# A change to a kernel

A Trainium2 kernel in Tile. Each change is traced through the code before it is run; then its result is given, and at the end why.

## The inputs

From the reference program:

~~~python
kernel_name = 'mk_xattn_ffn_d4_seqx_r8_c1eb67'
~~~

The reference program's inputs, by name, type and shape:

~~~text
x: float32 [4, 256, 256]
ctx_2048: float32 [4, 1601, 256]
pos_BxS2: int32 [4, 1601]
itok_BxS_4096_4607: int32 [4, 256]
L0_xattn_W_qkv: float32 [768, 256]
L0_xattn_W_o: float32 [256, 256]
L0_xattn_beta_q: float32 []
L0_xattn_beta_k: float32 []
L0_xattn_gate: float32 []
L0_xattn_log_tau: float32 []
L0_ffn_W1: float32 [8, 256, 512]
L0_ffn_b1: float32 [8, 512]
L0_ffn_W2: float32 [8, 512, 512]
L0_ffn_b2: float32 [8, 512]
L0_ffn_W3: float32 [8, 512, 256]
L0_ffn_b3: float32 [8, 256]
L0_ffn_Wg: float32 [256, 8]
L0_ffn_bg: float32 [8]
L1_xattn_Wq: float32 [2048, 256]
L1_xattn_Wk: float32 [512, 256]
L1_xattn_Wv: float32 [512, 256]
L1_xattn_Wo: float32 [256, 2048]
L1_xattn_q_norm_w: float32 [128]
L1_xattn_k_norm_w: float32 [128]
L1_ffn_weight: float32 [256, 256]
L1_ffn_scale_weight: float32 [256]
L1_ffn_bias: float32 [256]
L2_xattn_q_w: float32 [256, 256]
L2_xattn_q_b: float32 [256]
L2_xattn_k_w: float32 [256, 256]
L2_xattn_k_b: float32 [256]
L2_xattn_v_w: float32 [256, 256]
L2_xattn_v_b: float32 [256]
L2_xattn_k_img_w: float32 [256, 256]
L2_xattn_k_img_b: float32 [256]
L2_xattn_v_img_w: float32 [256, 256]
L2_xattn_v_img_b: float32 [256]
L2_xattn_o_w: float32 [256, 256]
L2_xattn_o_b: float32 [256]
L2_xattn_norm_q_w: float32 [256]
L2_xattn_norm_k_w: float32 [256]
L2_xattn_norm_k_img_w: float32 [256]
L2_ffn_Wg: float32 [256, 8]
L2_ffn_W1: float32 [8, 256, 352]
L2_ffn_W3: float32 [8, 256, 352]
L2_ffn_W2: float32 [8, 352, 256]
L2_ffn_sw1: float32 [256, 352]
L2_ffn_sw3: float32 [256, 352]
L2_ffn_sw2: float32 [352, 256]
L3_xattn_Wq: float32 [256, 2048]
L3_xattn_Wk: float32 [256, 512]
L3_xattn_Wv: float32 [256, 512]
L3_xattn_Wo: float32 [2048, 256]
L3_xattn_q_norm_w: float32 [128]
L3_xattn_k_norm_w: float32 [128]
L3_ffn_w_gate: float32 [256, 8]
L3_ffn_w_gate_up: float32 [8, 256, 256]
L3_ffn_w_down: float32 [8, 128, 256]
L3_ffn_w_sh_gate_up: float32 [256, 1024]
L3_ffn_w_sh_down: float32 [512, 256]
~~~

## The kernel

This version passes the check below. Parts that the changes do not touch are left out, as marked.

~~~python
import math
from contextlib import ExitStack, contextmanager
from itertools import chain
import concourse.bass as bass
import concourse.tile as tile
from concourse import mybir
from concourse._compat import with_exitstack
from concourse.masks import make_identity, make_upper_triangular
F32 = mybir.dt.float32
I32 = mybir.dt.int32
AF = mybir.ActivationFunctionType
ALU = mybir.AluOpType
AX = mybir.AxisListType
P = 128
B = 4
S = 256
D = 256
NC_ = 2
NJ = B * S // P
# ... lines 20 to 22 left out
E = 8
# ... lines 24 to 43 left out
def kernel_body(ctx: ExitStack, tc: tile.TileContext, A, out: bass.AP):
# ... lines 45 to 48 left out
    def ps_tile(shape, tag):
        return pools["ps"].tile(shape, F32, tag=tag, name=tag, bufs=pools[tag])
    def ps_sc():
        return ps_tile([P, 2, 512], "sc")
    def ps_tr():
        return ps_tile([P, 512], "tr")
    def ps_acc():
        return ps_tile([P, 512], "acc")
    def small(shape, tag, bufs=4):
        return sm.tile(shape, F32, tag=tag, name=tag, bufs=bufs)
    @contextmanager
    def rings(n, x=2, **banks):
        pools.update(banks or dict(sc=2, tr=2, acc=2))
        with ExitStack() as st:
            for k, bufs, space in (("w", n, "SB"), ("c", 1, "SB"), ("x", x, "SB"), ("ps", 2, bass.MemoryType.PSUM)):
                if bufs:
                    pools[k] = st.enter_context(
                        tc.tile_pool(name=k + "pool", bufs=bufs, space=getattr(bass.MemoryType, space))
                    )
            yield
# ... lines 69 to 79 left out
    def load_x(j):
        nc.sync.dma_start(X[j], A["x"][j * P : (j + 1) * P, :])
# ... lines 82 to 88 left out
    nc.gpsimd.iota(revi, [[-1, E]], base=E, channel_multiplier=0, allow_small_or_imprecise_dtypes=True)
    cst = pp.tile([P, 72], F32, tag="cst", name="cst")
    nc.sync.dma_start(cst, A["consts"])
# ... lines 92 to 96 left out
    def layernorm(nat=None):
        halves = []
        for hf in range(2):
            xt = pools["x"].tile([P, NC_, 512], F32, tag="xlnT", name="xlnT", bufs=2)
            for pr in range(2):
                ps = ps_tr()
# ... lines 103 to 120 left out
    def load_ctxT(b):
        t = pools["c"].tile([P, NC_, NCTX], F32, tag="ctxT", name="ctxT")
        nc.sync.dma_start(t, A["ctxT"][b])
# ... lines 124 to 129 left out
        ps = ps_acc()
# ... lines 131 to 133 left out
                nc.tensor.matmul(pv[:, j, :], xtok(xT, j, c), wg[:, c, :], start=(c == 0), stop=(c == NC_ - 1))
        lg = pool.tile([P, NJ, E], F32, tag="lg", name="lg")
        if bias is None:
            nc.vector.tensor_copy(lg, pv)
        else:
            nc.vector.tensor_tensor(lg, pv, bias.unsqueeze(1).to_broadcast([P, NJ, E]), ALU.add)
        mx = small([P, NJ], "rt_mx")
        nc.vector.tensor_reduce(mx, lg, AX.X, ALU.max)
        nc.vector.tensor_tensor(lg, lg, bc(mx, E), ALU.subtract)
        nc.scalar.activation(lg, lg, AF.Exp)
        s = small([P, NJ], "rt_s")
        nc.vector.tensor_reduce(s, lg, AX.X, ALU.add)
        nc.vector.reciprocal(s, s)
        pr = pool.tile([P, NJ, E], F32, tag="probs", name="probs")
        nc.vector.tensor_tensor(pr, lg, bc(s, E), ALU.mult)
        return pr
    def first_max(pool, p, tag):
        mx = small([P, NJ], tag + "_m")
        nc.vector.tensor_reduce(mx, p, AX.X, ALU.max)
        oh = pool.tile([P, NJ, E], F32, tag=tag, name=tag)
        nc.vector.tensor_tensor(oh, p, bc(mx, E), ALU.is_equal)
        nc.vector.tensor_tensor(oh, oh, revi.unsqueeze(1).to_broadcast([P, NJ, E]), ALU.mult)
        w = small([P, NJ], tag + "_w")
        nc.vector.tensor_reduce(w, oh, AX.X, ALU.max)
        nc.vector.tensor_tensor(oh, oh, bc(w, E), ALU.is_equal)
        return mx, oh
    def top2(pool, p):
        m1, o1 = first_max(pool, p, "oh1")
        rest = pool.tile([P, NJ, E], F32, tag="rest", name="rest")
        nc.vector.scalar_tensor_tensor(
            rest.rearrange("p j e -> p (j e)"), o1.rearrange("p j e -> p (j e)"), -2.0,
            p.rearrange("p j e -> p (j e)"), ALU.mult, ALU.add,
        )
        m2, o2 = first_max(pool, rest, "oh2")
        nc.vector.tensor_tensor(o1, o1, o2, ALU.add)
# ... lines 169 to 175 stand in the diff
        def load():
            src = A["l3a_wkv"].rearrange("p (c h v o) -> p v c h o", c=NC_, h=KVH, v=2)
            for v in range(2):
                for c in range(NC_):
                    nc.sync.dma_start(wkv[:, v, c].rearrange("p (h o) -> p h o", h=KVH), src[:, v, c])
        def project(b, k, v):
            o, n = CH[k]
            ps = ps_tile([P, 512], "kv")
            for c in range(NC_):
                nc.tensor.matmul(ps[:n], ctxT(b)[:, c, o : o + n], wkv[:, v, c, :], start=(c == 0), stop=(c == NC_ - 1))
            t = pool.tile([P, KVH, HD], F32, tag="kv3", name="kv3", bufs=8)
            nc.scalar.copy(t[:n].rearrange("p h o -> p (h o)"), ps[:n])
            return t
        def keys(b, k):
            n = CH[k][1]
            t = project(b, k, 0)
            sq = pool.tile([P, HD], F32, tag="sq3", name="sq3", bufs=1)
            ss = small([P, KVH], "ss3")
            for h in range(KVH):
                nc.scalar.activation(sq[:n], t[:n, h], AF.Square, scale=HD**-0.5, accum_out=ss[:n, h : h + 1])
            nc.gpsimd.tensor_scalar_add(ss[:n], ss[:n], 1e-6)
            nc.gpsimd.tensor_tensor(ss[:n], ss[:n], mhalf[:n, 0:KVH], ALU.pow)
            nc.gpsimd.tensor_tensor(t[:n], t[:n], ss[:n].unsqueeze(2).to_broadcast([n, KVH, HD]), ALU.mult)
            return t
        def values(b, k):
            n = CH[k][1]
            t = project(b, k, 1)
            nc.sync.dma_start(VD[b][:, 0:n, k, :].rearrange("h p d -> p h d"), t[:n])
        def turn(b, k, t, st):
            n = CH[k][1]
            g0, g1 = next(g for g in GROUPS if k < g[1])
            tr = ps_tr().rearrange("p (h k) -> p h k", h=KVH)
            for h in range(KVH):
                nc.tensor.transpose(tr[:, h, :n], t[:n, h], ident[:n, :n])
            i = (k - g0) * 32
            if n == P:
                nc.scalar.copy(st[:, :, :, i : i + 32], tr.rearrange("p h (r i) -> p h r i", r=4))
            else:
                for r in range(-(-n // 32)):
                    m = min(32, n - 32 * r)
                    nc.scalar.copy(st[:, :, r, i : i + m], tr[:, :, r * 32 : r * 32 + m])
            if k == g1 - 1:
                for h in range(KVH):
                    nc.sync.dma_start(
                        KD[b][h, :, :, g0 * 32 : g1 * 32], st[:, h, :, 0 : (g1 - g0) * 32]
                    )
        def parts():
            st, before = None, []
            for b in range(B):
                for k in range(EARLY[b]):
                    t = keys(b, k)
                    yield
                    if len(before) == 2:
                        turn(*before.pop(0))
                        yield
                    values(b, k)
                    yield
                    if k in [g[0] for g in GROUPS]:
                        st = pool.tile([P, KVH, 4, 160], F32, tag="kt3", name="kt3", bufs=3)
                        if k == GROUPS[-1][0]:
                            nc.gpsimd.memset(st[:, :, 2:4, 128:160], 0.0)
                    before.append((b, k, t, st))
            for v in before:
                turn(*v)
                yield
        return load, parts()
    def topk_attention(sending, KD, VD):
        ET = mybir.EngineType
        ch = chunks(NCTX)
        full = NCTX // P
        rounds = -(-TOPK0 // 8)
        PIECES = [(0, 512), (512, 512), (1024, 512), (1536, NCTX - 1536)]
        with (
            tc.tile_pool(name="l0a", bufs=2) as pool,
            tc.tile_pool(name="l0a1", bufs=1) as one,
            tc.manual_schedule(engines={ET.PE, ET.Activation, ET.DVE}),
        ):
            w = one.tile([P, 1024], F32, tag="w", name="w")
            nc.sync.dma_start(w, A["l0a_w"])
# ... lines 255 to 257 left out
            nc.sync.dma_start(sc4, A["l0a_s"].partition_broadcast(P))
            state = {}
            def fetch(b):
                t = pool.tile([P, NC_, NCTX], F32, tag="ctxT", name="ctxT", bufs=3)
                for o, n in PIECES if b == 0 else [(0, NCTX)]:
                    nc.sync.dma_start(t[:, :, o : o + n], A["ctxT"][b][:, :, o : o + n])
                if b == 0:
                    load_early()
                cn = pool.tile([P, len(ch), D], F32, tag="cn", name="cn")
                nc.sync.dma_start(
                    cn[:, 0:full, :], A["ctx"][b, 0 : full * P, :].rearrange("(c p) d -> p c d", p=P)
                )
                nc.sync.dma_start(cn[0 : NCTX - full * P, full, :], A["ctx"][b, full * P :, :])
                state[b] = dict(ctxT=t, cn=cn)
            load_early, early = keys_values_early(pool, one, lambda b: state[b]["ctxT"], KD, VD)
            fetch(0)
            for j in range(2, NJ):
                load_x(j)
            fetch(1)
# ... lines 277 to 294 left out
            def normed(b):
# ... lines 296 to 311 left out
                def queries():
                    ps = ps_tr()
# ... lines 314 to 316 left out
                            nc.tensor.transpose(pv[:, c, tt * P : (tt + 1) * P], xl[:, c * P : (c + 1) * P], ident)
                    xT = pool.tile([P, NC_, S], F32, tag="xT", name="xT", bufs=1)
                    nc.scalar.copy(xT, pv)
                    yield
                    ps = ps_acc()
                    pv = ps.rearrange("p (c t) -> p c t", c=NC_)
                    for oc in range(NC_):
                        for ic in range(NC_):
                            nc.tensor.matmul(
                                pv[:, oc, :], wq[:, ic, oc * P : (oc + 1) * P], xT[:, ic, :],
                                start=(ic == 0), stop=(ic == NC_ - 1),
                            )
                    QT = pool.tile([P, NC_, S], F32, tag="QT", name="QT")
                    nc.scalar.activation(QT, pv, AF.Copy, scale=coef)
                    state[b]["QT"] = QT
                    yield
                return stats, scale, queries
            def scores(i):
                b, tt = divmod(i, 2)
                sc = pool.tile([P, NCTX], F32, tag="sc", name="sc", bufs=3)
                for o, n in PIECES:
                    st = ps_tile([P, 512], "s1")
                    for c in range(NC_):
                        nc.tensor.matmul(
                            st[:, :n], state[b]["QT"][:, c, tt * P : (tt + 1) * P],
                            state[b]["ctxT"][:, c, o : o + n], start=(c == 0), stop=(c == NC_ - 1),
                        )
                    nc.scalar.copy(sc[:, o : o + n], st[:, :n])
                    if o + n == NCTX:
                        state["sc", i] = sc
                    yield
            def use(i):
                b, tt = divmod(i, 2)
                pe, cn = state["pe", i], state[b]["cn"]
                PT = pool.tile([P, len(ch), P], F32, tag="PT", name="PT")
# ... lines 352 to 365 stand in the diff
                        nc.tensor.matmul(
                            ps[:, c * P : (c + 1) * P], cn[:n, k, c * P : (c + 1) * P], PT[:n, k, :],
                            start=(k == 0), stop=(k == len(ch) - 1),
                        )
                OT = pool.tile([P, NC_ * P], F32, tag="OT", name="OT")
                nc.scalar.copy(OT, ps[:, 0:S])
                yield
                ps = ps_acc()
                for c in range(NC_):
                    nc.tensor.matmul(
                        ps[:, :D], OT[:, c * P : (c + 1) * P], wo[:, c, :], start=(c == 0), stop=(c == NC_ - 1)
                    )
                state["out", i] = ps
                yield
            def finish(i):
                nc.vector.scalar_tensor_tensor(
                    X[i], state.pop(("out", i))[:, :D], state["s", i], X[i], ALU.mult, ALU.add
                )
            stats, scale, queries = normed(0)
            stats()
            coefficient()
# ... lines 387 to 393 stand in the diff
                while made < upto:
                    next(early)
                    made += 1
            for i in range(NJ):
                b, tt = divmod(i, 2)
                if tt == 0 and b and b + 1 < B:
                    fetch(b + 1)
                if tt == 0 and b + 1 < B:
                    stats, scale, queries = normed(b + 1)
                    stats()
                sc = state["sc", i]
                m8 = small([P, rounds, 8], "m8", 2)
                work = pool.tile([P, NCTX], F32, tag="work", name="work", bufs=1)
                pe = pool.tile([P, NCTX], F32, tag="pe", name="pe")
                state["pe", i] = pe
                src = sc
                todo.get((i, -1), lambda: None)()
                if i in (1, 2):
                    blank(i - 1)
                base, goal = made, goals[i]
                own = iter(())
                if tt == 0 and b + 1 < B:
                    own = queries()
                if i + 1 < NJ:
                    own = chain(own, scores(i + 1))
                for q in range(rounds):
                    nc.vector.max(m8[:, q, :], src)
                    if q < rounds - 1:
                        nc.vector.match_replace(work, m8[:, q, :], src, LOWEST)
                        src = work
                    if q == 4 and i:
                        finish(i - 1)
                    if q:
                        todo.get((i, q), lambda: None)()
                    if q == 0:
                        nm = small([P, 1], "nm")
                        nc.vector.tensor_scalar_mul(nm, m8[:, 0, 0:1], -1.0)
# ... lines 431 to 445 stand in the diff
                nc.vector.scalar_tensor_tensor(pe, sc, thr, pe, ALU.is_ge, ALU.mult, accum_out=s)
                nc.vector.reciprocal(s, s)
                state["s", i] = s
            for _ in use(NJ - 1):
                pass
            finish(NJ - 1)
        r["last"] = batch(B - 1)
        return r
    ROOM = B * S
    ROW = D + 4
    MORE = (2 * ROOM - E) // P
    def sort_constants(pool):
        def table(shape, pattern, base, tag):
            t = pool.tile(shape, F32, tag=tag, name=tag)
            nc.gpsimd.iota(t, pattern, base=base, channel_multiplier=0, allow_small_or_imprecise_dtypes=True)
            return t
        k = dict(
            before=table([P, E], [[ROOM, E]], -1, "k_before"),
            first=table([P, E], [[ROOM, E]], P, "k_first"),
            step=table([P, E - 1], [[P, E - 1]], P, "k_step"),
            expert=table([P, E], [[1, E]], 0, "k_expert"),
            more=table([P, MORE], [[1, MORE]], 0, "k_more"),
            tri8=table([P, E, E], [[1, E], [-1, E]], 0, "k_tri8"),
        )
        nc.vector.tensor_scalar(k["tri8"], k["tri8"], 0.0, 1.0, ALU.is_ge, ALU.mult)
        k["tri"] = pool.tile([P, P], F32, tag="k_tri", name="k_tri")
        make_upper_triangular(nc, k["tri"], val=1.0, diag=True)
        k["ones"] = pool.tile([P, P], F32, tag="k_ones", name="k_ones")
        nc.gpsimd.memset(k["ones"], 1.0)
        return k
    def send_to_experts(pool, k, XS):
        wg = pool.tile([P, NC_, E], F32, tag="wg", name="wg")
        nc.sync.dma_start(wg, A["l0f_wg"])
        bg = pool.tile([P, E], F32, tag="bg", name="bg")
        nc.sync.dma_start(bg, A["l0f_bg"].partition_broadcast(P))
        z = pool.tile([P, ROW], F32, tag="empty", name="empty")
        nc.gpsimd.memset(z, 0.0)
        nc.gpsimd.iota(
            z[:, D : D + 1], [[0, 1]], base=B * S, channel_multiplier=1, allow_small_or_imprecise_dtypes=True
        )
        def blank(h):
            for o in range(h * 4 * ROOM, (h + 1) * 4 * ROOM, ROOM):
                n = ROOM if o + 2 * ROOM <= XS.shape[0] else XS.shape[0] - o
                nc.sync.dma_start(
                    XS[o : o + n, :].rearrange("(r p) d -> p r d", p=P), z.unsqueeze(1).to_broadcast([P, n // P, ROW])
# ... lines 491 to 496 left out
        def batch(b):
# ... lines 498 to 513 left out
            def logits():
                v["nat"] = []
                for i, j in enumerate(js):
                    mv, rstd = v["st"][i]
                    xl = pool.tile([P, ROW], F32, tag="nat", name="nat", bufs=4)
                    nc.vector.tensor_scalar(xl[:, 0:D], X[j], mv[:, 0:1], rstd, ALU.subtract, ALU.mult)
                    nc.gpsimd.iota(
                        xl[:, D : D + 1], [[0, 1]], base=j * P, channel_multiplier=1,
# ... lines 522 to 524 left out
                ps = ps_tr()
# ... lines 526 to 555 left out
            def ranks():
# ... lines 557 to 565 left out
                _, o2 = best(rest, m2, "r_o2")
# ... lines 567 to 582 left out
                )
                nx = small([P, E], "r_next", 2)
                nc.vector.tensor_tensor(nx, cum[:, 1, :], both[:, 1, :], ALU.add)
                r["cum"] = nx
                nc.vector.tensor_tensor(r["comb"][:, 2 * b : 2 * b + 2, :], both, p, ALU.mult)
                nc.vector.tensor_tensor(m1, m1, m2, ALU.subtract)
                for i, xl in enumerate(v["nat"]):
                    for q, val in enumerate((w1, m2, m1)):
                        nc.gpsimd.tensor_copy(xl[:, D + 1 + q : D + 2 + q], val[:, i : i + 1])
                v["o"] = (o1, o2)
            def send():
                at = t3("r_at")
                nc.vector.tensor_tensor(at, v["rk"], k["before"].unsqueeze(1).to_broadcast([P, 2, E]), ALU.add)
                f = small([P, 2, 2], "r_f", 2)
                for c, oh in enumerate(v["o"]):
                    nc.vector.tensor_tensor(oh, oh, at, ALU.mult)
                    nc.vector.tensor_reduce(f[:, c, :], oh, AX.X, ALU.add)
                nc.vector.tensor_copy(r["row"][:, b], f)
                for c in range(2):
                    for i in range(2):
                        ins = nc.gpsimd.indirect_dma_start(
                            XS[:, :], bass.IndirectOffsetOnAxis(ap=r["row"][:, b, c, i : i + 1], axis=0),
                            v["nat"][i], None,
                        ).ins
                        tc.declare_no_dep(ins, group="rows", reason="no two tokens have the same row of an expert")
                        tc.add_to_no_dep_group("rows", ins)
            return stats, logits, exps, ranks, send
        return r, batch, blank
    def sparse_moe(r, k, XS, XD, tabs):
        ET = mybir.EngineType
        NT = E + MORE
        with (
            tc.tile_pool(name="l0w", bufs=1) as wpool,
            tc.tile_pool(name="l0f", bufs=2) as pool,
            tc.tile_pool(name="l0f1", bufs=1) as one,
# ... lines 618 to 629 stand in the diff
            ps = ps_acc()
            nc.tensor.matmul(ps[:, 0:E], k["ones"], r["cum"], start=True, stop=True)
            cnt = small([P, E], "d_cnt", 1)
            nc.vector.tensor_copy(cnt, ps[:, 0:E])
            over = small([P, E, E - 1], "d_over", 1)
            nc.vector.tensor_tensor(
                over, cnt.unsqueeze(2).to_broadcast([P, E, E - 1]),
                k["step"].unsqueeze(1).to_broadcast([P, E, E - 1]), ALU.is_gt,
            )
            nc.vector.tensor_reduce(cnt, over, AX.X, ALU.add)
            upto = small([P, E], "d_upto", 1)
            t8 = small([P, E, E], "d_t8", 1)
            nc.vector.tensor_tensor(t8, k["tri8"], cnt.unsqueeze(1).to_broadcast([P, E, E]), ALU.mult)
            nc.vector.tensor_reduce(upto, t8, AX.X, ALU.add)
            oh = one.tile([P, MORE, E], F32, tag="d_oh", name="d_oh")
            g = one.tile([P, MORE, E], F32, tag="d_g", name="d_g")
            wide = [P, MORE, E]
            more = k["more"].unsqueeze(2).to_broadcast(wide)
            nc.vector.tensor_tensor(oh, more, upto.unsqueeze(1).to_broadcast(wide), ALU.is_ge)
            ex = small([P, MORE], "d_ex", 1)
            nc.vector.tensor_reduce(ex, oh, AX.X, ALU.add)
            nc.vector.tensor_tensor(
                oh, k["expert"].unsqueeze(1).to_broadcast(wide), ex.unsqueeze(2).to_broadcast(wide), ALU.is_equal
            )
            nc.vector.tensor_tensor(cnt, cnt, upto, ALU.subtract)
            nc.vector.scalar_tensor_tensor(cnt, cnt, float(P), k["first"], ALU.mult, ALU.add)
            nc.vector.scalar_tensor_tensor(
                g, more, float(P), cnt.unsqueeze(1).to_broadcast(wide), ALU.mult, ALU.add
            )
            nc.vector.tensor_tensor(g, g, oh, ALU.mult)
            row = small([P, MORE], "d_row", 1)
            nc.vector.tensor_reduce(row, g, AX.X, ALU.add)
            none = small([P, MORE], "d_none", 1)
            nc.vector.tensor_scalar(none, ex, E - 0.5, float(E * ROOM), ALU.is_gt, ALU.mult)
            nc.vector.tensor_tensor(row, row, none, ALU.add)
            nc.vector.tensor_scalar(ex, ex, E - 1.0, 4096.0, ALU.min, ALU.mult)
            ix = one.tile([P, 2, MORE], I32, tag="d_ix", name="d_ix")
            nc.vector.tensor_copy(ix[:, 0, :], row)
            nc.vector.tensor_copy(ix[:, 1, :], ex)
            def registers(engine, which, top):
                return nc.values_load_multi_w_load_instructions(
# ... lines 671 to 676 stand in the diff
            bias = one.tile([P, 2, MORE, 4], F32, tag="d_b", name="d_b")
            for layer in range(2):
                t4 = pool.tile([P, 1024], F32, tag="wd1024", name="d_t4", bufs=1)[:, 0 : MORE * 4 * E]
                t4 = t4.rearrange("p (d c e) -> p d c e", d=MORE, c=4)
                nc.vector.tensor_tensor(
                    t4, oh.unsqueeze(2).to_broadcast([P, MORE, 4, E]),
                    b12[:, layer].rearrange("p e c -> p c e").unsqueeze(1).to_broadcast([P, MORE, 4, E]), ALU.mult,
                )
                nc.vector.tensor_reduce(bias[:, layer], t4, AX.X, ALU.add)
            for h in range(2):
                cT = one.tile([E, 4 * P], F32, tag="cT", name="cT")
                tr = ps_tr()
                for q in range(4):
                    nc.tensor.transpose(tr[0:E, q * P : (q + 1) * P], r["comb"][:, h * 4 + q, :], ident)
                nc.scalar.copy(cT, tr[0:E, :])
                for q in range(4):
                    ps = ps_acc()
                    nc.tensor.matmul(ps[:, 0:D], cT[:, q * P : (q + 1) * P], b3, start=True, stop=True)
# ... lines 695 to 709 stand in the diff
                    nc.tensor.transpose(tr[:, c * P : (c + 1) * P], tiles[t]["x"][:, c * P : (c + 1) * P], ident)
                xT = pool.tile([P, NC_, P], F32, tag="xsT", name="xsT")
                nc.vector.tensor_copy(xT, tr[:, 0:D].rearrange("p (c t) -> p c t", c=NC_))
                tiles[t]["h"] = xT
            def weights(t, n):
                o, size = ((0, 1024), (1024, 2048))[n]
                if t < E:
                    w = W[:, t * 4096 + o : t * 4096 + o + size]
                else:
                    w = pool.tile([P, size], F32, tag=f"wd{size}", name=f"wd{size}", bufs=n + 1)
                    nc.vector.tensor_copy(w, W[:, bass.ds(at_dve[t - E] + o, size)])
                tiles[t]["w", n] = w.rearrange("p (c h) -> p c h", h=512)
            def layer(t, n):
                v = tiles[t]
                h, wt = v["h"], v["w", n]
                kc = wt.shape[1]
                ps = ps_acc()
                for hc in range(4):
                    for q in range(kc):
                        nc.tensor.matmul(
                            ps[:, hc * P : (hc + 1) * P], wt[:, q, hc * P : (hc + 1) * P], h[:, q, :],
                            start=(q == 0), stop=(q == kc - 1),
                        )
                nx = pool.tile([P, 4, P], F32, tag=f"h{n}", name=f"h{n}")
                for hc in range(4):
                    b = b12[:, n, t, hc : hc + 1] if t < E else bias[:, n, t - E, hc : hc + 1]
                    nc.scalar.activation(nx[:, hc, :], ps[:, hc * P : (hc + 1) * P], AF.Gelu, bias=b)
                v["h"] = nx
            def last(t):
                v = tiles[t]
                ps = ps_acc()
                for q in range(4):
                    if t < E:
                        o = t * 4096 + 3072 + q * D
                        w3 = W[:, o : o + D]
                    else:
                        w3 = W[:, bass.ds(at_pe[t - E] + (3072 + q * D), D)]
                    nc.tensor.matmul(ps[:, 0:D], v["h"][:, q, :], w3, start=(q == 0), stop=(q == 3))
                y = pool.tile([P, D], F32, tag="y", name="y", bufs=3)
                nc.vector.tensor_scalar(y, ps[:, 0:D], v["g"], 1.0, ALU.mult, ALU.mult)
                nc.gpsimd.indirect_dma_start(
                    XD[:, :], bass.IndirectOffsetOnAxis(ap=v["to"], axis=0), y, None, compute_op=ALU.add
                )
            def weigh(t):
                v = tiles[t]
                x = v["x"]
                v["to"] = small([P, 1], "y_to", 4).bitcast(I32)
                nc.vector.tensor_copy(v["to"], x[:, D : D + 1])
                g = small([P, 1], "y_g")
                w1 = float(E - t) if t < E else first[:, t - E : t - E + 1]
# ... lines 760 to 767 stand in the diff
                if t + 4 < NT:
                    fetch(t + 4)
                if t + 1 < NT:
                    turn(t + 1)
                if t < NT:
                    layer(t, 0)
                if t >= 2:
                    last(t - 2)
                if t < NT:
                    weigh(t)
                    weights(t, 1)
                if t + 1 < NT:
                    weights(t + 1, 0)
                if 1 <= t <= NT:
                    layer(t - 1, 1)
                if t >= 1:
                    next(angles, None)
            for _ in angles:
                pass
            for j in range(NJ):
                nc.sync.dma_start(X[j], XD[j * P : (j + 1) * P, :])
    def rope_tables(pool, tabs):
        nch = tabs[0].shape[1] - S // P
        nw = pool.tile([P, 2, HD], F32, tag="rt_nw", name="rt_nw", bufs=1)
        nc.sync.dma_start(nw, A["l1a_nw"].partition_broadcast(P))
        nc.vector.tensor_scalar_mul(nw[:, 0, :], nw[:, 0, :], HD**-0.5)
        def angle(b, c0, m, pf):
            r = pool.tile([P, m * 64], F32, tag="ang_r", name="ang_r", bufs=2)
            q = pool.tile([P, m * 64], F32, tag="ang_q", name="ang_q", bufs=2)
            nc.vector.tensor_tensor(
                r.rearrange("p (c f) -> p c f", c=m),
                pf[:, c0 : c0 + m].unsqueeze(2).to_broadcast([P, m, 64]),
                invf.unsqueeze(1).to_broadcast([P, m, 64]), ALU.mult,
            )
# ... lines 802 to 810 left out
        def products(b, c0, m, r, q):
            sin, cos = (v.rearrange("p (c f) -> p c f", c=m) for v in (r, q))
            for w, m, at in ((nw[:, 1, :], m, c0), (nw[:, 0, :], S // P, nch)):
                if at == nch and c0:
# ... lines 815 to 826 left out
        for b in range(B):
            pi = pool.tile([P, nch], I32, tag="pos_i", name="pos_i", bufs=2)
            nc.sync.dma_start(pi, A["pos"][b])
            pf = pool.tile([P, nch], F32, tag="pos_f", name="pos_f", bufs=2)
            yield
            nc.vector.tensor_copy(pf, pi)
            for c0 in range(0, nch, 3):
                m = min(3, nch - c0)
                waiting.append((b, c0, m, *angle(b, c0, m, pf)))
                yield
# ... lines 837 to 841 left out
    def gqa(xT, key, tabs=None, early=None):
# ... lines 843 to 846 left out
        W = nch * 32
        lens = [sum(max(0, min(32, n - 32 * r)) for _, n in ch) for r in range(4)]
# ... lines 849 to 852 left out
        with (
            tc.tile_pool(name=key, bufs=2) as pool,
            tc.tile_pool(name=key + "1", bufs=1) as one,
            tc.manual_schedule(engines={ET.PE, ET.Activation, ET.DVE, ET.Pool}),
        ):
            if not rope:
                nw = one.tile([P, 2, HD], F32, tag="nw", name="nw")
                nc.sync.dma_start(nw, A[key + "_nw"].partition_broadcast(P))
# ... lines 861 to 864 left out
            for i in range(3):
                t = ps_tile([P, 512], f"sc{i}")
                nc.vector.memset(t[64:P, lens[3] : W], LOWEST)
# ... lines 868 to 873 left out
            def weights(u):
# ... lines 875 to 879 left out
                for t, n in ((wkv, "_wkv"), (wq, "_wq")):
                    nc.sync.dma_start(t, A[key + n].rearrange("p (c h o) -> p c h o", c=NC_, h=KVH)[:, :, kv, :])
                nc.sync.dma_start(wo, A[key + "_wo"].rearrange("p (k h o) -> p k h o", k=KVH, h=GRP)[:, kv])
# ... lines 883 to 885 left out
            def keys_values(u):
                st = state[u]
                if "KT" not in st:
                    st["KT"] = pool.tile([P, 4, W], F32, tag="KT", name="KT")
                    st["V"] = pool.tile([P, nch, HD], F32, tag="V", name="V", bufs=3)
                return st["KT"], st["V"]
            def load_keys(u, t):
# ... lines 893 to 895 left out
                def load():
                    KT, V = keys_values(u)
                    KD, VD = (d[b][kv] for d in early[1:])
                    nc.sync.dma_start(KT[:, :, 0 : n * 32], KD[:, :, 0 : n * 32])
                    nc.sync.dma_start(V[:, 0:whole], VD[:, 0:whole])
                    if n > whole:
                        nc.sync.dma_start(V[0 : NCTX - whole * P, whole], VD[0 : NCTX - whole * P, whole])
                at(t, "early", load)
            def produce_keys(u, g, t):
                b = u // KVH
                pair = pairs[g]
                c0, n, m = 2 * g, pair[0][1], len(pair)
# ... lines 908 to 911 left out
                def fetch():
                    if c0 >= lead:
                        v["x"] = pool.tile([P, NC_, 2 * P], F32, tag="cx", name="cx", bufs=4)
                        nc.sync.dma_start(v["x"][:, :, 0 : m * n], A["ctxT"][b, :, :, o : o + m * n])
                    if rope:
                        v["tab"] = pool.tile([P, 2, 2, HD], F32, tag="tab", name="tab", bufs=4)
                        nc.sync.dma_start(v["tab"][:, 0:m], tabs[b][:, c0 : c0 + m])
                def project():
                    st = state[u]
                    keys_values(u)
                    v["ps"] = ps_tr().rearrange("p (i o) -> p i o", i=2)
                    for i in range(m):
                        for c in range(NC_):
                            lhs = v["x"][:, c, i * P : i * P + n] if c0 >= lead else xtok(xT, b * 2 + c0 + i, c)
# ... lines 926 to 928 left out
                def norm():
# ... lines 930 to 935 left out
                    evac(state[u]["V"][:n, c0 : c0 + m, :], v["ps"][:n, :m, HD:])
# ... lines 937 to 944 left out
                def transpose():
                    v["tr"] = ps_tr()
                    for i in range(m):
                        nc.tensor.transpose(v["tr"][:, i * P : i * P + n], v["k"][:n, i, :], ident[:n, :n])
                def out():
                    KT, tr = state[u]["KT"], v["tr"]
                    if n == P:
                        evac(
                            KT[:, :, c0 * 32 : (c0 + m) * 32].rearrange("p r (k i) -> p k r i", k=m),
                            tr[:, 0 : m * P].rearrange("p (k r i) -> p k r i", k=m, r=4),
                        )
                    else:
                        for r in range(-(-n // 32)):
                            k = min(32, n - 32 * r)
                            evac(KT[:, r, c0 * 32 : c0 * 32 + k], tr[:, r * 32 : r * 32 + k])
                at(t - 3, "early", fetch)
# ... lines 961 to 976 left out
            def produce_queries(u, tt, t):
                b = u // KVH
                v = {}
                def fetch():
                    if rope:
                        v["tab"] = pool.tile([P, 2, HD], F32, tag="tabq", name="tabq")
                        nc.sync.dma_start(v["tab"], tabs[b][:, nch + tt])
                def project():
                    if tt == 0:
                        state[u]["QT"] = pool.tile([P, 2, GRP * P], F32, tag="QT", name="QT")
                    v["ps"] = ps_tr()
# ... lines 988 to 1013 left out
                def transpose():
                    v["tr"] = ps_tr()
# ... lines 1016 to 1019 left out
                at(t - 3, "early", fetch)
                begin(t, project, norm, scale, rotate, transpose, out)
            def scores(i, q):
# ... lines 1023 to 1027 left out
                if q % 2 == 0:
                    pes.append(pool.tile([P, 4, W], F32, tag="pe", name="pe", bufs=4))
                pe = pes[q // 2]
                made = []
                for a in range(2):
# ... lines 1033 to 1041 left out
                    made.append((sc[:, 0:W], pe[:, k, :], ms[:, 0, g * 4 + k : g * 4 + k + 1], ms[:, 1, g * 4 + k : g * 4 + k + 1]))
                def rest():
                    for sc, w, top, s in made:
# ... lines 1045 to 1047 left out
            def combine(i):
# ... lines 1049 to 1051 left out
                def turn():
                    tr = ps_tr()
# ... lines 1054 to 1068 left out
                def back():
                    v["tr"] = ps_tr()
# ... lines 1071 to 1093 left out
            def values(i):
# ... lines 1095 to 1112 left out
                def project():
                    v["ps"] = ps_tr()
# ... lines 1115 to 1127 left out
            for u in range(units):
                made = -(-loaded(u) // 2)
                n = len(pairs) - made + 2
                t0 = 16 * (u - 1) - 4 if u else -13
                if made:
# ... lines 1133 to 1135 left out
                for g in range(n):
# ... lines 1137 to 1139 left out
                    else:
                        produce_keys(u, made + g - 2, t)
# ... lines 1142 to 1155 left out
    def linear(xT):
        with tc.tile_pool(name="l1f", bufs=1) as one:
            w = wslot()
            nc.sync.dma_start(w[:, 0:512], A["l1f_w"])
            wt = w[:, 0:512].rearrange("p (c o) -> p c o", c=NC_)
            sb = one.tile([P, 2, D], F32, tag="sb", name="sb")
            nc.sync.dma_start(sb, A["l1f_sb"].partition_broadcast(P))
# ... lines 1163 to 1170 left out
    def image_text(xT):
# ... lines 1172 to 1182 left out
        with (
            tc.tile_pool(name="l2a", bufs=2) as pool,
            tc.tile_pool(name="l2a1", bufs=1) as one,
            tc.manual_schedule(engines={ET.PE, ET.Activation, ET.DVE, ET.Pool}),
        ):
            w = one.tile([P, 3072], F32, tag="w", name="w")
            nc.sync.dma_start(w, A["l2a_w"])
# ... lines 1190 to 1194 left out
            for kind, lo, hi in ((0, 0, P), (1, 0, half), (1, half, P), (2, 0, P)):
                nc.sync.dma_start(
                    kvp[lo:hi, kind, :], A["l2a_kvp"][1 if kind == 2 or lo else 0].partition_broadcast(hi - lo)
                )
            qp = one.tile([P, 3, D], F32, tag="qp", name="qp")
            nc.sync.dma_start(qp, A["l2a_qp"].partition_broadcast(P))
# ... lines 1201 to 1233 left out
            def fetch(b):
                state[b] = dict(
                    ctxT=load_ctxT(b),
                    KT=pool.tile([P, G4, NCTX], F32, tag="KT", name="KT"),
                    QT=pool.tile([P, G4, S], F32, tag="QT0", name="QT0"),
                )
            def produce_queries(b, tt, t, bank):
# ... lines 1241 to 1257 left out
                def transpose():
                    v["tr"] = ps_tr().rearrange("p (g t) -> p g t", g=G4)
# ... lines 1260 to 1272 left out
            def produce_keys(b, k, t, bank):
# ... lines 1274 to 1285 left out
                def norm():
# ... lines 1287 to 1289 left out
                    for lo, hi, place in [[(0, n, k)], [(0, half, k), (half, n, nch)], [(0, n, k)]][kind]:
                        vk = vbufs[b % 2][lo:hi, place, 0 : NH2 * VW].rearrange("p (h d) -> p h d", h=NH2)
# ... lines 1292 to 1298 left out
                def transpose():
                    v["tr"] = ps_tr().rearrange("p (g t) -> p g t", g=G4)
# ... lines 1301 to 1331 left out
            def queries(i, t):
                b, g = groups[i]
                v = {}
                def transpose():
                    v["tr"] = ps_tr()
# ... lines 1337 to 1346 left out
            def weights(i, k):
# ... lines 1348 to 1353 left out
                for q, (o, _) in enumerate(pair):
# ... lines 1355 to 1363 left out
            def values(i, c):
# ... lines 1365 to 1368 left out
                for q, (o, n) in enumerate(pairs[c]):
                    k = 2 * c + q
                    kind = (k >= mixed) + (k > mixed)
                    for a, place in [[(0, k)], [(0, k), (1, nch)], [(1, k)]][kind]:
                        for j in range(4):
                            h = g * 4 + j
                            nc.tensor.matmul(
                                acc[32 * j : 32 * j + 32, a, :], V[:n, place, h * VW : h * VW + 32], pt[:n, j, q, :],
                                start=(k == 0), stop=(k == nch - 1), skip_group_check=True,
                            )
            def finish(i, t):
# ... lines 1380 to 1384 left out
                def transpose():
                    v["tr"] = ps_tr()
# ... lines 1387 to 1409 left out
                def turn():
                    v["tr"] = ps_tr()
# ... lines 1412 to 1421 left out
                def project():
                    v["ps"] = ps_tr()
# ... lines 1424 to 1440 left out
            for b in range(B):
                t0 = LEN * G4 * (b - 1) if b else first
                at(t0 - 2 if b else t0, "early", lambda b=b: fetch(b))
                for k in range(nch + 2):
                    t = t0 + (k // 5 * LEN + SLOTS[k % 5] if b else k)
                    bank = (lambda: ps_sc()[:, 0, :]) if b == 0 else ps_tr
# ... lines 1447 to 1478 left out
    def capacity_moe(xT, nat):
        with (
            tc.tile_pool(name="l2f", bufs=2) as pool,
            tc.tile_pool(name="l2f1", bufs=1) as one,
        ):
            wg = one.tile([P, NC_, E], F32, tag="wg", name="wg")
            nc.sync.dma_start(wg, A["l2f_wg"])
            shw = wslot()
            nc.sync.dma_start(shw[:, 0:2176], A["l2f_sw"])
# ... lines 1488 to 1498 left out
            nc.gpsimd.iota(slot, [[1, CAP]], base=0, channel_multiplier=0, allow_small_or_imprecise_dtypes=True)
# ... lines 1500 to 1506 left out
            place = one.tile([P, NJ, E], F32, tag="place", name="place")
            nc.vector.tensor_tensor(place, pv, oh, ALU.mult)
            nc.vector.tensor_scalar_add(place, place, -1.0)
            seat = one.tile([P, NJ, E, CAP], F32, tag="seat", name="seat")
            for j in range(NJ):
                nc.vector.tensor_tensor(
                    seat[:, j], slot.unsqueeze(1).to_broadcast([P, E, CAP]),
                    place[:, j, :].unsqueeze(2).to_broadcast([P, E, CAP]), ALU.is_equal,
# ... lines 1515 to 1527 left out
            for e in range(E):
                w = wslot()
                nc.sync.dma_start(w[:, 0:2176], A["l2f_w"][e])
# ... lines 1531 to 1544 left out
                ps = ps_tr()
# ... lines 1546 to 1548 left out
            s1, s3, s2 = views(shw)
            for hf in range(2):
                hS = pool.tile([P, 3, 512], F32, tag="hS", name="hS")
                for hc, (o, n) in enumerate(H2C):
                    pg, pu = ps_acc(), ps_acc()
                    for ps, wt in ((pg, s1), (pu, s3)):
# ... lines 1555 to 1559 left out
                for t in range(4):
                    ps = ps_tr()
# ... lines 1562 to 1566 left out
            for j in range(NJ):
                sT = pool.tile([P, E, P], F32, tag="sT", name="sT")
                for k in range(2):
                    tr = ps_tr()
# ... lines 1571 to 1577 left out
    def shared_moe(xT):
        with (
            tc.tile_pool(name="l3f", bufs=2) as pool,
            tc.tile_pool(name="l3f1", bufs=1) as one,
        ):
            wg = one.tile([P, NC_, E], F32, tag="wg", name="wg")
            nc.sync.dma_start(wg, A["l3f_wg"])
            ws = []
            for k in range(2):
                w = wslot()
                nc.sync.dma_start(w[:, 0:3072].rearrange("p (e f) -> p e f", e=4), A["l3f_w"][:, k * 4 : (k + 1) * 4, :])
                ws += [w[:, i * 768 : (i + 1) * 768] for i in range(4)]
            shw = wslot()
            nc.sync.dma_start(shw[:, 0:3072], A["l3f_sw"])
# ... lines 1592 to 1606 left out
            for gus, downs, e in parts:
                for hf in range(2):
# ... lines 1609 to 1615 left out
                    for t in range(4):
                        j = hf * 4 + t
                        ps = ps_tr()
# ... lines 1619 to 1630 left out
    dp = ctx.enter_context(tc.tile_pool(name="dram", bufs=1, space=bass.MemoryType.DRAM))
    tabs = [dp.tile([P, nch1, 2, HD], F32, tag=f"rope{b}", name=f"rope{b}") for b in range(B)]
    KD, VD = [], []
    for b in range(B):
        KD.append(dp.tile([KVH, P, 4, len(CH) * 32], F32, tag=f"keys{b}", name=f"keys{b}"))
        VD.append(dp.tile([KVH, P, len(CH), HD], F32, tag=f"values{b}", name=f"values{b}"))
    XS = dp.tile([E * ROOM + P, ROW], F32, tag="xs", name="xs")
    XD = dp.tile([ROOM + P, D], F32, tag="xd", name="xd")
    with tc.tile_pool(name="sort", bufs=1) as sortp:
        k = sort_constants(sortp)
        with rings(0, x=0, s1=2, kv=2, tr=2, acc=2):
            r = topk_attention(lambda: send_to_experts(sortp, k, XS), KD, VD)
        with rings(0, x=0, tr=3, acc=5):
            sparse_moe(r, k, XS, XD, tabs)
# ... lines 1645 to 1654 left out
    with rings(0, sc0=1, sc1=1, sc2=1, tr=4, acc=1):
        gqa(layernorm(), "l3a", early=(EARLY, KD, VD))
# ... lines 1657 to 1664 left out
def _layout(np, a):
# ... lines 1666 to 1681 left out
    r["l0a_w"] = cat([_fold(np, g("W_qkv")[:D].T), _fold(np, g("W_o").T)], 1)
# ... lines 1683 to 1688 left out
    r["l0f_w"] = np.stack([cat([_fold(np, g(k)[e]) for k in ("W1", "W2", "W3")], 1) for e in range(E)])
    for key, name in (("l1a", "L1_xattn_"), ("l3a", "L3_xattn_")):
        g = lambda k: a[name + k]
        wq, wk, wv, wo = (g(k).T if key == "l1a" else g(k) for k in ("Wq", "Wk", "Wv", "Wo"))
# ... lines 1693 to 1697 left out
    r["l1f_w"] = _fold(np, a["L1_ffn_weight"].T)
    r["l1f_sb"] = np.stack([a["L1_ffn_scale_weight"], a["L1_ffn_bias"]])
    g = lambda k: a["L2_xattn_" + k]
    both = lambda p: cat([g(p[0]).T, g(p[1]).T], 1)
    r["l2a_w"] = cat(
        [_fold(np, both(("k_w", "v_w"))), _fold(np, both(("k_img_w", "v_img_w"))),
         _fold(np, g("q_w").T), _fold(np, g("o_w").T)], 1,
# ... lines 1705 to 1733 left out
~~~

## The check

Each version is built for the chip and then run in the instruction-level simulator with its race detector on. The run must end, and the outputs must be finite and agree with the reference within bounds. A version can fail by a data race, a semaphore race, a deadlock, NaN or inf, wrong values, a read of memory that it has not written, or a refusal by the build. The simulator fills memory that was never written with NaN and refuses most reads of bytes that still belong to an earlier tile. Tile gives a tile its slot at its first write; tiles of one tag take their slots in the order in which the code first writes them, while other ready work may be reordered; a deadlock over slots is found when the kernel is built. The race detector takes semaphore waits and drains, with what follows from them, as order. Queue order serves between TensorE's matmuls and transposes, except in the row-tile case below; on another engine it does not order a compute instruction's write after an earlier compute instruction's read, whatever the distance. It also counts as data races, when nothing orders them, two engines on one PSUM bank and 32-partition quadrant, reads included; two matmuls from different row tiles of one tiling mode into one bank and quadrant; and two Pool instructions in which different Q7 cores both read or both write the same 16 partitions, the cores being counted from each operand's start partition. A wait on an engine's compute instruction covers its earlier compute instructions. Most reads of SBUF or PSUM bytes last written under another tensor's name are refused, padding included.

## Change 1, to the kernel above

~~~diff
--- before.py
+++ after.py
@@ -169,7 +169,7 @@
         nc.vector.tensor_tensor(o1, o1, p, ALU.mult)
         return m1, m2, o1
     CH = chunks(NCTX)
-    EARLY = [len(CH), len(CH), 4, 0]
+    EARLY = [len(CH), 12, 0, 0]
     def keys_values_early(pool, one, ctxT, KD, VD):
         GROUPS = [(0, 4), (4, 8), (8, len(CH))]
         wkv = one.tile([P, 2, NC_, KVH * HD], F32, tag="wkv3", name="wkv3")
@@ -352,14 +352,13 @@
                 groups = range(0, len(ch), 4)
                 for c0 in groups:
                     group = ch[c0 : c0 + 4]
-                    ps = ps_tr()
+                    ps = ps_tr() if c0 % 8 else ps_tile([P, 512], "s1")
                     pv = ps.rearrange("p (c t) -> p c t", c=4)
                     for m, (o, n) in enumerate(group):
                         nc.tensor.transpose(pv[:n, m, :], pe[:, o : o + n], ident)
                     n = group[0][1]
                     nc.scalar.copy(PT[:n, c0 : c0 + len(group), :], pv[:n, 0 : len(group), :])
-                    if c0:
-                        yield
+                yield
                 ps = ps_acc()
                 for c in range(NC_):
                     for k, (o, n) in enumerate(ch):
@@ -387,7 +386,7 @@
             scale()
             for _ in chain(queries(), scores(0)):
                 pass
-            goals = [18, 29, 37, 48, 56, 67, 75, 3 * sum(EARLY)]
+            goals = [13, 23, 31, 41, 49, 59, 66, 3 * sum(EARLY)]
             made = 0
             def fill(upto):
                 nonlocal made
@@ -431,15 +430,14 @@
                         if tt == 0 and b + 1 < B:
                             scale()
                         for m, _ in enumerate(use(i - 1) if i else ()):
-                            if m in (0, 1, 3):
-                                fill(made + 1)
+                            fill(min(goal, made + (2, 1, 0)[m]))
                         base = made
                     else:
                         if q == 2:
                             nc.scalar.activation(pe, sc, AF.Exp, bias=nm)
-                        next(own, None)
-                        next(own, None)
-                        fill(base + (goal - base) * q // (rounds - 1))
+                        for m in (2 * q - 1, 2 * q):
+                            next(own, None)
+                            fill(base + (goal - base) * m // (2 * rounds - 2))
                 last = TOPK0 - 1
                 thr = m8[:, last // 8, last % 8 : last % 8 + 1]
                 s = small([P, 1], "s0")
@@ -618,12 +616,14 @@
             tc.manual_schedule(engines={ET.PE, ET.Activation, ET.DVE}),
         ):
             W = wpool.tile([P, E * 4096], F32, tag="w", name="w")
-            for e in range(E):
-                nc.sync.dma_start(W[:, e * 4096 : (e + 1) * 4096], A["l0f_w"][e])
             b12 = one.tile([P, 2, E, 4], F32, tag="b12", name="b12")
             nc.sync.dma_start(b12, A["l0f_b12"])
             b3 = one.tile([E, D], F32, tag="b3", name="b3")
             nc.sync.dma_start(b3, A["l0f_b3"])
+            def load(experts):
+                for e in experts:
+                    nc.sync.dma_start(W[:, e * 4096 : (e + 1) * 4096], A["l0f_w"][e])
+            load(range(3))
             angles = rope_tables(one, tabs)
             for f in r["last"]:
                 f()
@@ -671,6 +671,16 @@
                     ix[0:1, which, :], engines=[engine], min_val=0, max_val=top,
                     skip_runtime_bounds_check_because="made from counts of tokens that add up to twice their number",
                 )[1]
+            tiles = [{} for _ in range(NT)]
+            def place(t, T):
+                return T[t * ROOM : t * ROOM + P, :] if t < E else T[bass.ds(rows[t - E], P), :]
+            def fetch(t):
+                x = pool.tile([P, ROW], F32, tag="xs", name="xs", bufs=5)
+                nc.sync.dma_start(x, place(t, XS))
+                tiles[t]["x"] = x
+            for t in range(4):
+                fetch(t)
+            load(range(3, E))
             rows = registers(ET.SP, 0, E * ROOM)
             at_pe = registers(ET.PE, 1, (E - 1) * 4096)
             at_dve = registers(ET.DVE, 1, (E - 1) * 4096)
@@ -695,15 +705,8 @@
                     j = h * 4 + q
                     residual(j, ps[:, 0:D])
                     nc.sync.dma_start(XD[j * P : (j + 1) * P, :], X[j])
-            tiles = [{} for _ in range(NT)]
-            def place(t, T):
-                return T[t * ROOM : t * ROOM + P, :] if t < E else T[bass.ds(rows[t - E], P), :]
             first = one.tile([P, MORE], F32, tag="d_first", name="d_first")
             nc.vector.tensor_scalar(first, ex, -1.0 / 4096.0, float(E), ALU.mult, ALU.add)
-            def fetch(t):
-                x = pool.tile([P, ROW], F32, tag="xs", name="xs", bufs=5)
-                (nc.scalar if t < 4 else nc.sync).dma_start(x, place(t, XS))
-                tiles[t]["x"] = x
             def turn(t):
                 tr = ps_tr()
                 for c in range(NC_):
@@ -760,8 +763,6 @@
                 nc.vector.tensor_scalar(g, x[:, D + 1 : D + 2], w1, x[:, D + 3 : D + 4], ALU.is_equal, ALU.mult)
                 nc.vector.tensor_tensor(g, g, x[:, D + 2 : D + 3], ALU.add)
                 v["g"] = g
-            for t in range(4):
-                fetch(t)
             turn(0)
             weights(0, 0)
             for t in range(NT + 2):
~~~

### Trace

1. The hunks, in order.
   - (a) `EARLY` goes from `[len(CH), len(CH), 4, 0]` to `[len(CH), 12, 0, 0]`. It touches `parts()`, tags `kv3`, `kt3`, DRAM `KD`/`VD`, and layer 3's `early=(EARLY, KD, VD)`.
   - (b) In `use`, transposes of groups with `c0 % 8 == 0` take PSUM tag `s1` instead of `tr`, and the yields become one after all groups.
   - (c) `goals` gets new numbers.
   - (d) The fill loop at q == 1 and the interleaving of `own` with `fill` change.
   - (e) `W` is loaded for 3 experts first.
   - (f) `tiles`, `place`, `fetch` and four fetches move up, on the sync queue, before `load(range(3, E))` and before `rows = registers(ET.SP, ...)`.
   - (g), (h) The old places of these are removed.

2. Size of CH. `GROUPS` ends at `len(CH)`, and `kt3` has width 160 = 5*32, so the last group (8, len) has at most 5 chunks. `memset(st[:, :, 2:4, 128:160])` fits a fifth chunk that is short, so len(CH) = 13. `PIECES` ends with 1536..NCTX, agreeing with 12 full chunks and a partial one. The partial fills rows r = 0 and 1 and one column of r = 2; the memset covers r = 2, 3.
   Old sum: 13+13+4 = 30, `3*30 = 90`. New sum: 13+12+0+0 = 25, last goal 75. Old goals 18..75, 90 scale to 13..66, 75.

3. Does EARLY[1] = 12 leave group 2 of batch 1 unsent? `turn` sends when `k == g1 - 1`, and for the last group g1 = len(CH) = 13, so k = 12 is needed. With `EARLY[1] = 12`, k runs 0..11. Groups (0,4) and (4,8) are sent at k = 3 and 7. Group (8,13) gets `st` at k = 8, chunks 8..11 are copied in, and no `dma_start` to `KD` follows.
   `values` still writes `VD[1][:, 0:n, k, :]` for k = 8..11. The keys of chunks 8..11 for batch 1 therefore never reach `KD[1]` columns 256..384.

4. What does layer 3 read? `load_keys`:
   `nc.sync.dma_start(KT[:, :, 0 : n * 32], KD[:, :, 0 : n * 32])`, with `n` set in lines left out, from `loaded(u)` presumably or from `early[0]`. `loaded` itself is not printed. `made = -(-loaded(u) // 2)` and `produce_keys(u, made + g - 2, t)` show that the loaded count runs up to a number of chunks, with the rest produced in pairs of two chunks. If loaded is EARLY[b] = 12, then KT columns 0..384 are read from KD[1], of which 256..384 were never written.
   Could `loaded` round down to a group end, or subtract? The printed code has `for g in range(n)` with `n = len(pairs) - made + 2`. For EARLY = 13, made = 7 = len(pairs) (2*6+1), n = 2; for 4, made = 2, n = 7. The `+ 2` pertains to a branch calling something other than `produce_keys` when g < 2. The hidden branch is in lines 1137 to 1139.

5. Does `loaded(u)` differ per head or limit itself? Its definition lies in the left-out lines 883 to 885. The name takes `u`, and `b = u // KVH`, so it could be simply EARLY[b]. `if n > whole` in `load` with `whole` a count of full chunks, and `V[:, 0:whole]`, fit n = EARLY[b], whole = min(n, NCTX//P). For n = 12: whole = 12, the `n > whole` arm is skipped. With 13 the tail arm is taken. Nothing there caps n to a group end.
   Rounding is possible only in an unseen line; the printed evidence favours n = 12. The old values 13 and 4 were both group ends, as was 0, so no printed line of the passing version needed such rounding.

6. Question: does the pending third `st` do anything else? `turn` for k = 8..11 writes `st[:, :, :, i:i+32]` for i = 0..96, and no reader follows. The memset at 128..160 likewise is unread. `kt3` bufs = 3: stores for batch 0 take 3 and for batch 1 three more, each released after its last access, so slots rotate. No deadlock comes from that.

7. Can the reading of `KD[1]` columns 256..384 be something else's bytes? `KD` is `dp.tile` in DRAM with bufs 1 and a tag per batch; only `turn` writes it. `KD[1]` is otherwise untouched, so unwritten memory, NaN-filled, is loaded into KT by `load`. The simulator's check names a read of memory that the version has not written.
   The DMA of NaN bytes would then either be refused as an uninitialized read, or carry NaN into scores. The check lists the read as its own failure, and it comes before any use.

8. Counts of parts against goals: each k yields three times at most: after `keys`, after `turn` when `before` holds two, after `values`; the final two turns yield once each. Total = 25*3 = 75: 25 keys, 23 + 2 turns, 25 values. Final goal 75 matches, so `next(early)` never raises StopIteration.
   Goals also need batch readiness. `ctxT(b)` reads `state[b]["ctxT"]`, b = 0 and 1, fetched before the loop. Batch 1 ends at part 75, reached at i = 7; the `ctxT` ring has bufs 3. `fetch(2)` at i = 2 takes the third slot and `fetch(3)` at i = 4 takes slot 0, whose last reader must have been issued before. Batch 0 parts: 13*3 = 39 roughly, with two turns delayed; projections of batch 0 lie within part 38 or so. Goal for i = 3 is 41, so batch 0's projections are issued before i = 4. That closes.

9. Hunk (b): `s1` bufs 2, `tr` bufs 3 per `rings(0, x=0, s1=2, kv=2, tr=2, acc=2)`, correctly 2 for `tr`; 8 banks in all. Groups c0 = 0, 4, 8, 12 alternate s1, tr, s1, tr. Each is copied by `nc.scalar.copy` in order, after which the slot frees. `use` now yields once after groups, then after OT, then at the end: m = 0, 1, 2, and `(2, 1, 0)[m]` has three entries. In the generator each tile's copy is written before its slot is needed again, so no cycle appears.

10. Hunk (d): m runs 2q-1, 2q for q = 2..rounds-1; the last m = 2*rounds-2 gives goal exactly. `own` gets the same two steps per round.

11. Hunks (e), (f): `tiles`, `place` and `fetch` are defined before use; `place(t, XS)` for t < 4 < E never reads `rows`. Reads of XS rows follow the indirect writes through `r["last"]`, run before. Tag `xs` has 5 slots, four taken. `W` is read per expert after its own load. These close.

12. The forecast rests on step 7: `EARLY[1] = 12` is not a group end, so keys of chunks 8..11 of batch 1 are never stored, while layer 3 loads 12 chunks. It is met on every schedule. The doubt is the unseen definition of `loaded`, which might round to group ends. The likeliest first failure is a read of never-written DRAM, ahead of NaN downstream.

Verdict before the run: it reads memory that it has not written, or goes out of bounds (chance of passing: 12 in 100).

### Result

The version produced NaN or inf.

~~~text
NonfiniteError: keys1_90 has 65536 nan elements, 33.33333333333333%
~~~

## Trying a fix

Step 7 found this fault. `keys1` is `KD[1]`; the refused read of one head spans 128*4*384 = 196608 elements, and 65536 = 128*4*128 are columns 256..384. `EARLY[1] = 12` set it off; the send in `turn` must also close a batch's cut-off group.

~~~diff
--- before.py
+++ after.py
@@ -215,8 +215,8 @@
                     m = min(32, n - 32 * r)
                     nc.scalar.copy(st[:, :, r, i : i + m], tr[:, :, r * 32 : r * 32 + m])
-            if k == g1 - 1:
+            if k + 1 in (g1, EARLY[b]):
                 for h in range(KVH):
                     nc.sync.dma_start(
-                        KD[b][h, :, :, g0 * 32 : g1 * 32], st[:, h, :, 0 : (g1 - g0) * 32]
+                        KD[b][h, :, :, g0 * 32 : (k + 1) * 32], st[:, h, :, 0 : (k + 1 - g0) * 32]
                     )
         def parts():
~~~

At k = 11 of batch 1 the store sends columns 0..128 of `st`, all written by the copies of chunks 8..11, into columns 256..384 of `KD[1]`. Full groups send what they sent before, and the 75 parts stay. The remaining risk is layer 3: chunk 12 is now produced there behind twelve loaded ones, through lines left out. The passing version already mixed loaded and produced chunks with 4, so a pass is likely. Chance of passing: 84 in 100.

The patched version passed the check.

The run confirms the cure: the cut-off group is now sent, and full groups are stored as before. It was not run on a chip. The patch gives up no printed part of the change; the other hunks passed together with it and are not proven singly. That the old 4 "mixed loaded and produced chunks" rests on the left-out `loaded`.

## Why change 1 failed

The rule comes from the kernel's own code: every column that a reader loads must first be sent, and a store that fires at a group's end serves a loop only if the loop gets there. Before the change each nonzero entry of `EARLY` was a group end, so no group was left open. A chip would be harmed too, since those keys would be whatever HBM held (not run).

The trace in hindsight. Steps 3 and 7 decided it. Steps 4 and 5 inferred n = 12, since the definitions of `loaded` and `n` are left out; the message bears that out, so no rounding down to a group end takes place. Steps 7 and 12 and the verdict put a read of unwritten memory first as the kind of failure, while the check reported NaN, counted over the bytes of that load.

Step 9 has false words: "`tr` bufs 3". The call has `tr=2`, as the same sentence then says, and 2+2+2+2 = 8 banks. Step 5 calls 0 a group end, but the ends are 4, 8 and 13; with 0 no keys are made early. Step 2 says that the old goals scale to the new ones, but 18 * 75/90 is 15, not 13. Step 1 (d) puts the fill loop at q == 1 and step 10 starts the interleaving at q = 2. By its indentation the loop over `use(i - 1)` stands under `if q == 0:`, and the `else:` covers q = 1 to rounds - 1; the last m, 2*rounds-2, is right. The finding rests on none of these.

Step 8's "39 roughly" and "38 or so" were estimates. Batch 0's last projection falls in part 4 + 11*3 = 37, below the goal of 41, so its finding holds. The total of 75 recounts as 25 + 23 + 2 + 25.

To carry over. When a change moves the end of a loop whose stores happen only at fixed group ends, check that the new last index closes a group, that the partial group is still stored before a reader loads any of it, or that no reader loads from the group left open.
